# A change to a kernel

A Trainium2 kernel in raw Bass. Each change is traced through the code before it is run; then its result is given, and at the end why.

## The inputs

From the reference program:

~~~python
kernel_name = 'mk_prb_d1_jaxref_r8_58ccf2'
_drawn_inputs = setup_inputs
def setup_inputs(seed: int=0):
    np.random.seed(seed)
    _w = jnp.asarray
    def _L0_attn_setup():
        import jax, jax.numpy as jnp
        import numpy as np
        B, S, D = (2, 256, 256)
        N_HEADS, N_KV_HEADS = (16, 4)
        HEAD_DIM = D // N_HEADS
        def _apply_rope(xh, positions):
            Dh = xh.shape[-1]
            half = Dh // 2
            freqs = 1.0 / 10000.0 ** (jnp.arange(half, dtype=jnp.float32) / half)
            angles = positions[:, None].astype(jnp.float32) * freqs[None, :]
            cos, sin = (jnp.cos(angles), jnp.sin(angles))
            xp = xh.reshape(*xh.shape[:-1], half, 2)
            x0, x1 = (xp[..., 0], xp[..., 1])
            r0 = x0 * cos - x1 * sin
            r1 = x0 * sin + x1 * cos
            return jnp.stack([r0, r1], axis=-1).reshape(xh.shape)
        key = jax.random.key(seed)
        ks = jax.random.split(key, 5)
        x = jax.random.normal(ks[0], (B, S, D), dtype=jnp.float32)
        W_q = jax.random.normal(ks[1], (D, D), dtype=jnp.float32) * 0.02
        W_k = jax.random.normal(ks[2], (D, N_KV_HEADS * HEAD_DIM), dtype=jnp.float32) * 0.02
        W_v = jax.random.normal(ks[3], (D, N_KV_HEADS * HEAD_DIM), dtype=jnp.float32) * 0.02
        W_o = jax.random.normal(ks[4], (D, D), dtype=jnp.float32) * 0.02
        return {'x': x, 'W_q': W_q, 'W_k': W_k, 'W_v': W_v, 'W_o': W_o}
    _L0_attn_in = _L0_attn_setup()
    def _L0_ffn_setup():
        import jax, jax.numpy as jnp
        import numpy as np
        NUM_EXPERTS = 8
        TOP_K = 2
        HIDDEN = 256
        INTER = 256
        SWIGLU_LIMIT = 7.0
        BATCH, SEQ = (4, 256)
        key = jax.random.key(seed)
        k0, k1, k2, k3, k4 = jax.random.split(key, 5)
        x = jax.random.normal(k0, (BATCH, SEQ, HIDDEN), jnp.float32)
        Wr = jax.random.normal(k1, (HIDDEN, NUM_EXPERTS), jnp.float32) * 0.02
        Wg = jax.random.normal(k2, (NUM_EXPERTS, HIDDEN, INTER), jnp.float32) * 0.02
        Wu = jax.random.normal(k3, (NUM_EXPERTS, HIDDEN, INTER), jnp.float32) * 0.02
        Wd = jax.random.normal(k4, (NUM_EXPERTS, INTER, HIDDEN), jnp.float32) * 0.02
        return {'hidden_states': x, 'Wr': Wr, 'Wg': Wg, 'Wu': Wu, 'Wd': Wd}
    _L0_ffn_in = _L0_ffn_setup()
    _d = {'L0_attn_x': _L0_attn_in['x'], 'L0_attn_W_q': _L0_attn_in['W_q'], 'L0_attn_W_k': _L0_attn_in['W_k'], 'L0_attn_W_v': _L0_attn_in['W_v'], 'L0_attn_W_o': _L0_attn_in['W_o'], 'L0_ffn_Wr': _L0_ffn_in['Wr'], 'L0_ffn_Wg': _L0_ffn_in['Wg'], 'L0_ffn_Wu': _L0_ffn_in['Wu'], 'L0_ffn_Wd': _L0_ffn_in['Wd']}
    _x0 = _d['L0_attn_x']
    _d['L0_attn_x'] = jax.random.normal(jax.random.fold_in(jax.random.key(seed), 1), (2, 1024, 256), dtype=_x0.dtype)
    del _x0
    return _d
def setup_inputs(seed=0):
    import zlib
    import numpy as np
    out = dict(_drawn_inputs(seed))
    spreads = {}
    factors = {'L0_attn_W_q': 8.0,
     'L0_attn_W_k': 8.0,
     'L0_attn_W_v': 8.0,
     'L0_attn_W_o': 8.0,
     'L0_ffn_Wr': 5.458,
     'L0_ffn_Wg': 4.736,
     'L0_ffn_Wu': 4.683,
     'L0_ffn_Wd': 4.686}
    for name, (base, spread) in spreads.items():
        noise = np.random.default_rng([zlib.crc32(name.encode()), seed]).standard_normal(out[name].shape)
        drawn = base * np.exp(spread * noise) if base else spread * noise
        out[name] = jnp.asarray(drawn.astype(out[name].dtype))
    for name, factor in factors.items():
        out[name] = (out[name] * factor).astype(out[name].dtype)
    return out
~~~

## The kernel

This version passes the check below. Parts that the changes do not touch are left out, as marked.

~~~python
import math
from contextlib import ExitStack
import numpy as np
import concourse.bass as bass
from concourse import mybir
F32 = mybir.dt.float32
F32R = mybir.dt.float32r
BF16 = mybir.dt.bfloat16
I32 = mybir.dt.int32
U32 = mybir.dt.uint32
ALU = mybir.AluOpType
ACT = mybir.ActivationFunctionType
X_AXIS = mybir.AxisListType.X
P = 128
HD = 16
LN_EPS = 1e-5
CLAMP = 7.0
FAR = 3.0e38
def build(nc, x, w_q, w_k, w_v, w_o, w_r, w_g, w_u, w_d, cos_t, sin_t, out):
    B, S, D = x.shape
    C = D // P
    NH = w_q.shape[1] // HD
    KV = w_k.shape[1] // HD
    R = NH // KV
    E, _, F = w_g.shape
    NT = B * S // P
    ST_T = S // P
    G = B * KV
    HALF = S // 2
    KT = S // P
    QT = HALF // P
# ... lines 32 to 50 stand in the diff
        def sb(name, shape, dt=F32):
            return ctx.enter_context(nc.sbuf_tensor(name, shape, dt))
        def sem(name):
            return ctx.enter_context(nc.semaphore(name))
# ... lines 55 to 57 left out
        KC = KV // 2
        attn_t = big[:, 0:KC * B * S].rearrange("p (c t) -> p c t", c=KC)
        probs = [big[:, KC * B * S + i * R * HALF:KC * B * S + (i + 1) * R * HALF]
                 .rearrange("p (r q) -> p r q", r=R) for i in range(2)]
        xs = sb("xs", [P, NT, D])
        xn = sb("xn", [P, NT, D])
        xn_t = [sb(f"xn_t{k}", [P, C, HALF]) for k in range(2 * B)]
        wqk = sb("wqk", [P, C, (NH + KV) * HD])
        wvr = sb("wvr", [P, C, KV * HD + E])
# ... lines 67 to 76 stand in the diff
        std = [sb(f"std{h}", [P, TB]) for h in range(2)]
        rstd = [sb(f"rstd{h}", [P, TB]) for h in range(2)]
        neg_shift = [sb(f"neg_shift{h}", [P, TB]) for h in range(2)]
        eps = sb("eps", [P, 1])
        v_all = sb("v_all", [P, NT, KV * HD])
        ident = sb("ident", [P, P])
        earlier = sb("earlier", [P, P])
# ... lines 84 to 116 left out
        rows = [in_spare(i, D) for i in range(4)]
# ... lines 118 to 125 left out
        qs = [sb(f"qs{i}", [P, 2, HALF], F32R) for i in range(4)]
        ka = [sb(f"ka{p}", [P, 2, HALF], F32R) for p in range(2)]
        kb = [sb(f"kb{p}", [P, 2, HALF], F32R) for p in range(2)]
        ms = [sb(f"ms{p}", [P, 2, HALF], F32R) for p in range(2)]
        ones_r = sb("ones_r", [P, P], F32R)
        v_st = [sb(f"v_st{p}", [P, KT, 32]) for p in range(2)]
        mx = [sb(f"mx{h}", [P, R * QT, 2]) for h in range(2)]
        neg_mx = sb("neg_mx", [P, R * QT])
# ... lines 134 to 141 stand in the diff
        hot_tile = spare.bitcast(BF16)[:, 2 * NT * P:2 * NT * (P + SLOTS)].rearrange("p (n w) -> p n w", w=SLOTS)
        y_got = [rope_a[0][:, k * D:(k + 1) * D] for k in range(2)]
        fin = [rope_a[1 + i // 2][:, i % 2 * D:(i % 2 + 1) * D] for i in range(4)]
        bank = [ctx.enter_context(nc.psum_tensor(f"bank{i}", [P, 1024], F32)) for i in range(4)]
# ... lines 146 to 149 left out
        pj_ps = [[half_bank(i) for i in ((4, 5, 6) if k % 2 else (0, 1, 3))] for k in range(2 * B)]
# ... lines 151 to 159 left out
        mx_ps = [half_bank(4), half_bank(5), half_bank(6)]
        o_ps = half_bank(7)
        wo_ps = mx_ps
# ... lines 163 to 170 left out
        stacks_padded = sem("stacks_padded")
# ... lines 172 to 185 left out
        rope_done = sem("rope_done")
# ... lines 187 to 209 left out
        act_t_ready = sem("act_t_ready")
        y_ready = sem("y_ready")
        y_copied = sem("y_copied")
# ... lines 213 to 225 stand in the diff
        exp_done = sem("exp_done")
        products_done = sem("products_done")
        o_free = sem("o_free")
# ... lines 229 to 237 left out
        BLOCKS = 2 * B
        PARTS = [(k, 2) for k in range(BLOCKS - 1)] + [(k, m) for k in range(BLOCKS) for m in range(2)] + [(BLOCKS - 1, 2)]
        NP = len(PARTS)
        VECTOR_COS = (3, 5, 7)
        AHEAD = 2
# ... lines 243 to 249 stand in the diff
            if k == BLOCKS - 1:
                return pj_ps[k][m]
            return xn_t[k][:, m, :] if m < 2 else rope_hi[k][:, 0:HALF].bitcast(F32)
        def stored_before(q):
            return sum(32 if PARTS[o][1] < 2 else 64 for o in range(q % 3, q, 3))
        SHARED = 15
        def shared_with(t):
            n = t - (SLOTS - SHARED)
            return list(range(4 * STEPS * n // SHARED, 4 * STEPS * (n + 1) // SHARED))
        def out_tiles(n):
            return (range(0, KT), range(KT, KT + QT), range(KT + QT, NT))[n]
        def first_use(k):
            return 4 * k + (k > 0)
# ... lines 263 to 275 stand in the diff
            for k in range(2 * B):
                sp.dma_start(xs[:, k * TB:(k + 1) * TB, :], xt[:, k * TB:(k + 1) * TB, :]).then_inc(x_loaded[k], 16)
            wo_rows = w_o.rearrange("(r c s d) n -> r s d c n", r=R, s=2, d=HD)
            with sp.Fori(0, E) as e:
                for c in range(C):
                    sp.dma_start(wgu[:, e, c, 0:F], w_g[e, c * P:(c + 1) * P, :]).then_inc(experts_loaded, 16)
                    sp.dma_start(wgu[:, e, c, F:2 * F], w_u[e, c * P:(c + 1) * P, :]).then_inc(experts_loaded, 16)
                    sp.dma_start(wdn[:, e, c, :], w_d[e, c * P:(c + 1) * P, :]).then_inc(experts_loaded, 16)
            for r in range(R):
                for s in range(2):
                    sp.dma_start(wo_s[32 * r + HD * s:32 * r + HD * (s + 1), :, :], wo_rows[r, s]).then_inc(wo_loaded, 16)
            def store_part(q):
                k, m = PARTS[q]
                n, done = q % 3, qk_stored[q % 3]
                b, cols = k // 2, slice(k % 2 * HALF, (k % 2 + 1) * HALF)
                sp.wait_ge(lo_ready, q + 1)
                if m < 2:
                    q_rows = q_hl[b, 8 * m:8 * m + 8, :, cols].rearrange("n (s d) q -> s n d q", s=2)
                    sp.dma_start(q_rows[0], rope_hi[n][:, 0:HALF].bitcast(F32)).then_inc(done, 16)
                    sp.dma_start(q_rows[1], rope_lo[n][:, 0:HALF].bitcast(F32)).then_inc(done, 16)
                else:
                    for j, half in enumerate((rope_hi, rope_hi, rope_lo, rope_lo)):
                        sp.dma_start(k_st[b, :, HD * j:HD * (j + 1), k % 2, :],
                                     half[n][0:KV * HD, :].bitcast(F32)).then_inc(done, 16)
            def store_y(t, i):
                sp.wait_ge(y_copied, t + 1)
                sp.dma_start(rows_out[bass.ts(t, P), :], y_s[i]).then_inc(y_stored[i], 16)
            for q in range(NP):
# ... lines 304 to 306 left out
            for t in range(NP - 2, NP):
                store_y(t, t % 4)
            def load_q(g, h, i):
                b, kv = g // KV, g % KV
                src = q_hl[b].rearrange("(r k) d q -> k d r q", k=KV)[kv][:, :, h * HALF:(h + 1) * HALF]
                for s in range(2):
                    for j in range(2):
                        rows_from = STACK * s + 2 * HD * j
                        sp.dma_start(qs[i][rows_from:rows_from + 2 * HD, :, :].bitcast(F32),
# ... lines 316 to 328 stand in the diff
                        sp.dma_start(ms[i][row:row + 1, :, :].rearrange("o j (t c) -> o (j t) c", c=P).bitcast(F32),
                                     part[i][STEPS * s:STEPS * (s + 1), :].bitcast(F32)).then_inc(m_loaded[i], 16)
            for m in range(3):
                sp.wait_ge(qk_stored[m], stored_before(NP + m))
# ... lines 333 to 339 left out
            with sp.Fori(NP // 4, SLOTS // 4 - 2) as j:
                for i in range(4):
                    store_y(4 * j + i, i)
            for t in range(4 * (SLOTS // 4 - 2), SLOTS - 9):
# ... lines 344 to 350 stand in the diff
            def period(g, p, last):
                sp.wait_ge(st_ready, 2 * KT * 2 * g + 1)
                load_kb(g + 1, 1 - p)
                if not last:
                    sp.wait_ge(mx_scored, NI * (2 * g + 2) - 1)
# ... lines 356 to 362 stand in the diff
                        load_q(g + 2, h, 2 * p + h)
            with sp.Fori(0, G // 2 - 1) as j:
                for p in range(2):
                    period(2 * j + p, p, False)
            period(G - 2, 0, True)
            sp.wait_ge(mx_taken, taken(2 * G, 1))
            load_m(1)
            for t in range(NT):
                sp.wait_ge(fin_ready, t + 1)
                sp.dma_start(out_t[:, t, :], fin[t % 4]).then_inc(stored[t % 4], 16)
            for i in range(4):
                sp.wait_ge(stored[i], 16 * NT // 4)
        @block.gpsimd
        def _(pool):
# ... lines 377 to 398 left out
                pool.memset(v_st[p][:, :, HD + 1:], 0.0).then_inc(pool_made, 1)
                pool.memset(v_st[p][:, :, HD:HD + 1], 1.0).then_inc(pool_made, 1)
            pool.wait_ge(pool_made, 16)
# ... lines 402 to 409 stand in the diff
                    out=rows[t % 4], out_offset=None, in_=xn_d[:, :],
                    in_offset=bass.IndirectOffsetOnAxis(ap=token_of[:, t:t + 1], axis=0)).then_inc(rows_loaded[t % 4], 16)
            def times_cos(q):
                (k, m), n, rows_q = PARTS[q], q % 3, part_rows(q)
                if not vector_cos(q):
# ... lines 415 to 418 left out
                    pool.tensor_tensor(rope_a[n][0:rows_q, 0:HALF], projected(k, m)[0:rows_q, :],
                                       cos_s[0:rows_q, k % 2 * HALF:(k % 2 + 1) * HALF], ALU.mult).then_inc(cos_done, 1)
            def times_sin(q):
                (k, m), n, rows_q = PARTS[q], q % 3, part_rows(q)
                pool.wait_ge(swapped, q + 1)
                pool.tensor_tensor(rope_b[n][0:rows_q, :], rope_b[n][0:rows_q, :],
                                   sin_s[0:rows_q, k % 2 * HALF:(k % 2 + 1) * HALF], ALU.mult).then_inc(sin_done, 1)
# ... lines 426 to 432 left out
            pool.wait_ge(xn_stored, 16 * 2 * B)
# ... lines 434 to 438 left out
            for t in range(4, SLOTS):
# ... lines 440 to 442 left out
                if q < NP:
# ... lines 444 to 446 left out
            def stage_v(g, p):
                pool.tensor_copy(v_st[p][:, :, 0:HD],
                                 v_all[:, (g // KV) * ST_T:(g // KV + 1) * ST_T, (g % KV) * HD:(g % KV + 1) * HD]).then_inc(v_staged, 1)
            pool.wait_ge(vr_taken, 4 * B)
# ... lines 451 to 455 left out
            def mix_tile(t):
                for k in range(2):
                    pool.indirect_dma_start(
                        out=y_got[k][:, :], out_offset=None, in_=rows_out[:, :],
                        in_offset=bass.IndirectOffsetOnAxis(ap=place_i[:, k * NT + t:k * NT + t + 1], axis=0)
# ... lines 461 to 466 left out
                pool.tensor_tensor(y_got[0][:, :], y_got[0][:, :], y_got[1][:, :], ALU.add).then_inc(mix, 1)
                pool.wait_ge(mix, 4 * t + 3)
                pool.tensor_tensor(xs[:, t, :], xs[:, t, :], y_got[0][:, :], ALU.add).then_inc(mix, 1)
                pool.wait_ge(mix, 4 * t + 4)
            MIX_UNITS = 12
            for u in range(2 * G - 1):
# ... lines 473 to 481 left out
                if g % 2 and g < G - 1:
                    pool.wait_ge(attn_ready, g + h)
                    q0 = g // KV * S + h * HALF
                    pool.tensor_copy(attn_t[:, g % KV // 2, q0:q0 + HALF], o_t[h]).then_inc(o_t_free, 1)
                if h and g < G - 2:
# ... lines 487 to 489 left out
        def _(act):
            def by_chunk(w):
                return w.rearrange("(c p) n -> p c n", p=P)
            act.dma_start(wvr[:, :, 0:KV * HD], by_chunk(w_v)).then_inc(small_loaded, 16)
            act.dma_start(wvr[:, :, KV * HD:], by_chunk(w_r)).then_inc(small_loaded, 16)
# ... lines 495 to 498 left out
            def copy_columns(k):
                for c in range(C):
                    act.wait_ge(tr_ready, C * k + c + 1)
                    act.activation(xn_t[k][:, c, :], tr_ps[c], ACT.Copy).then_inc(xn_t_ready, 1)
# ... lines 503 to 506 left out
            for k in range(2 * B):
# ... lines 508 to 510 left out
                for j in range(TB // 2, TB):
                    last = act.activation(xn[:, k * TB + j, :], xs[:, k * TB + j, :], ACT.Identity,
                                          bias=neg_shift[k % 2][:, j:j + 1], scale=rstd[k % 2][:, j:j + 1])
# ... lines 514 to 516 left out
            copy_columns(2 * B - 1)
            act.wait_ge(diff_ready, 1)
            act.activation(gate_t[:, 1, :], gate_t[:, 0, :], ACT.Exp).then_inc(gate_exp, 1)
            for k in range(BLOCKS - 1):
                act.wait_ge(pj_ready, 3 * (k + 1))
                for m in range(3):
                    rows_m = (P, P, KV * HD)[m]
                    act.activation(projected(k, m)[0:rows_m, :], pj_ps[k][m][0:rows_m, :], ACT.Copy).then_inc(pj_copied, 1)
            act.wait_ge(hot_tile_ready, 1)
            act.activation(in_tile[:, :, 1, :], hot_tile, ACT.Copy, scale=partition_no[:, 0:1]).then_inc(in_tile_ready, 1)
            def high_part(q):
                n, rows_q = q % 3, part_rows(q)
                act.wait_ge(rope_done, q + 1)
                if q >= 3:
# ... lines 531 to 548 stand in the diff
                                   ACT.Copy).then_inc(rows_t_ready, 1)
                if not first:
# ... lines 551 to 557 stand in the diff
            for q in range(AHEAD - 1):
                high_part(q)
            for t in range(NP):
# ... lines 561 to 575 stand in the diff
                        act.wait_ge(products_done, s - 1)
                    for j in range(2):
# ... lines 578 to 590 stand in the diff
            for b in range(B):
                for h in range(2):
                    k = 2 * b + h
                    t0 = b * ST_T + h * TB
# ... lines 595 to 611 left out
                    for j in range(TB // 2):
                        last = nc.vector.tensor_scalar(xn[:, t0 + j, :], xs[:, t0 + j, :], mean_var[h][:, j, 0:1],
                                                       rstd[h][:, j:j + 1], ALU.subtract, ALU.mult)
                    last.then_inc(xn_ready, 1)
            for b in range(B):
                for h in range(2):
# ... lines 618 to 620 left out
                    vr = vr_ps[k][:, 0:TB * (KV * HD + E)].rearrange("p (t n) -> p t n", t=TB)
                    nc.vector.tensor_copy(v_all[:, t0:t0 + TB, :], vr[:, :, 0:KV * HD]).then_inc(vr_taken, 1)
                    nc.vector.tensor_copy(logits[:, t0:t0 + TB, :], vr[:, :, KV * HD:]).then_inc(vr_taken, 1)
# ... lines 624 to 629 left out
            dve.wait_ge(vr_taken, 4 * B)
            numbers = expert_no[:, 0:NT, :]
            def pick(lg, k):
                link(nc.vector.tensor_reduce(top[:, k, :], lg[:, :, :], X_AXIS, ALU.max))
                link(nc.vector.tensor_tensor(cand[:, :, :], lg[:, :, :],
                                             top[:, k, :].unsqueeze(2).to_broadcast([P, NT, E]), ALU.is_ge))
                link(nc.vector.scalar_tensor_tensor(cand[:, :, :], cand[:, :, :], -float(E), numbers,
                                                    ALU.mult, ALU.add))
                link(nc.vector.tensor_reduce(choice[:, k, :], cand[:, :, :], X_AXIS, ALU.min))
# ... lines 639 to 641 left out
            link(nc.vector.scalar_tensor_tensor(logits2[:, :, :], onehot[:, 0, :, :], -FAR, logits[:, :, :],
                                                ALU.mult, ALU.add))
            pick(logits2, 1)
            nc.vector.engine_nop().then_inc(choices_ready, 1)
            nc.vector.tensor_tensor(gate_t[:, 0, :], top[:, 1, :], top[:, 0, :], ALU.subtract).then_inc(diff_ready, 1)
# ... lines 647 to 649 left out
            src, step = 0, 1
            while step < 2 * NT:
                a, z = sums[src], sums[1 - src]
                nc.vector.tensor_copy(z[:, 0:step, :], a[:, 0:step, :])
                link(nc.vector.tensor_tensor(z[:, step:, :], a[:, step:, :], a[:, 0:2 * NT - step, :], ALU.add))
                src, step = 1 - src, 2 * step
            incl = sums[src]
            link(nc.vector.tensor_tensor(over[:, :, :], incl[:, 2 * NT - 1, :].unsqueeze(2).to_broadcast([P, E, NT]),
                                         limit[:, :, :], ALU.is_gt))
            link(nc.vector.reduce_sum(n_tiles[:, :], over[:, :, :], axis=X_AXIS))
            csrc, step = 1, 1
            while step < E:
                a, z = cum[csrc] if step > 1 else n_tiles, cum[1 - csrc]
                nc.vector.tensor_copy(z[:, 0:step], a[:, 0:step])
                link(nc.vector.tensor_tensor(z[:, step:], a[:, step:], a[:, 0:E - step], ALU.add))
                csrc, step = 1 - csrc, 2 * step
            ends = cum[csrc]
            link(nc.vector.tensor_tensor(n_tiles[:, :], ends[:, :], n_tiles[:, :], ALU.subtract))
            link(nc.vector.tensor_scalar(n_tiles[:, :], n_tiles[:, :], float(P), None, ALU.mult))
            link(nc.vector.tensor_tensor(totals[:, :, :].rearrange(flat), incl[:, :, :].rearrange(flat), total_ps, ALU.subtract))
            link(nc.vector.tensor_tensor(totals[:, :, :].rearrange(flat), totals[:, :, :].rearrange(flat),
                                         rank_ps, ALU.add))
            link(nc.vector.tensor_tensor(totals[:, :, :], totals[:, :, :],
                                         n_tiles[:, :].unsqueeze(1).to_broadcast([P, 2 * NT, E]), ALU.add))
            link(nc.vector.tensor_tensor(totals[:, :, :].rearrange(flat), totals[:, :, :].rearrange(flat),
                                         onehot[:, :, :, :].rearrange("p k t e -> p (k t e)"), ALU.mult))
            link(nc.vector.reduce_sum(place[:, :], totals[:, :, :], axis=X_AXIS))
# ... lines 677 to 681 left out
            dve.wait_ge(xn_stored, 16 * 2 * B)
            dve.wait_ge(tr_ready, C * 2 * B)
# ... lines 684 to 690 left out
                                        row_no[:, :].unsqueeze(1).to_broadcast([P, 8, P]), ALU.is_equal).then_inc(in_row_ready, 1)
            def rope_sum(q):
                if 1 <= q <= NP:
# ... lines 694 to 708 stand in the diff
                    dve.wait_ge(hi_ready, q - 1)
                    dve.wait_ge(rope_done, q - 1)
                    if q >= 5:
                        dve.wait_ge(qk_stored[n], stored_before(q - 2))
                    cols_q = part_cols(q - 2)
                    nc.vector.tensor_tensor(rope_lo[n][0:rows_q, 0:cols_q], rope_a[n][0:rows_q, 0:cols_q],
                                            rope_hi[n][0:rows_q, 0:cols_q].bitcast(F32), ALU.subtract).then_inc(lo_ready, 1)
                if q < NP:
                    (k, m), n, rows_q = PARTS[q], q % 3, part_rows(q)
# ... lines 718 to 721 left out
                    if q >= 3:
                        dve.wait_ge(rope_done, q - 2)
                    nc.vector.stream_shuffle(rope_b[n][0:rows_q, :], projected(k, m)[0:rows_q, :],
                                             [d ^ 1 for d in range(32)]).then_inc(swapped, 1)
                    if vector_cos(q):
                        dve.wait_ge(hi_ready, q - 2)
                        dve.wait_ge(lo_ready, q - 2)
                        nc.vector.tensor_tensor(rope_a[n][0:rows_q, 0:HALF], projected(k, m)[0:rows_q, :],
                                                cos_s[0:rows_q, k % 2 * HALF:(k % 2 + 1) * HALF], ALU.mult).then_inc(cos_done, 1)
# ... lines 731 to 733 left out
            link(nc.vector.reduce_sum(slot_e[:, :], slot_ge[:, :, :], axis=X_AXIS))
# ... lines 735 to 737 left out
            nc.vector.tensor_tensor(token_of[:, :], inverse_ps[:, SLOTS:], token_part[:, :], ALU.add).then_inc(tokens_ready, 1)
            dve.wait_ge(gate_exp, 1)
            link(nc.vector.tensor_scalar(gate_t[:, 2, :], gate_t[:, 1, :], 1.0, None, ALU.add))
            link(nc.vector.reciprocal(gate[:, 0, :], gate_t[:, 2, :]))
            nc.vector.tensor_tensor(gate[:, 1, :], gate_t[:, 1, :], gate[:, 0, :], ALU.mult).then_inc(gates_ready, 1)
# ... lines 743 to 761 stand in the diff
            def split_maxima(v, h, i, sent):
                dve.wait_ge(mx_scored, i)
                if sent is not None:
                    dve.wait_ge(m_loaded[h], sent)
                turned = mx_ps[TURN % 3][0:R * QT, 0:P]
                nc.vector.tensor_copy(m_hi[h][:, :], turned).then_inc(m_hi_ready, 1)
                dve.wait_ge(m_hi_ready, v + 1)
                nc.vector.tensor_tensor(m_lo[h][:, :], turned, m_hi[h][:, :].bitcast(F32), ALU.subtract).then_inc(mx_taken, 1)
            def first_max(n):
                v, k = n // (2 * STEPS), n // 2 % STEPS
                if n % 2 == 0:
                    take_a(v, v, k)
                else:
                    take_b(v, v, k)
                    if v and k == 0:
                        split_maxima(0, 0, scored(1, TURN), None)
                    if k == STEPS - 1:
                        join_maxima(v, v)
            def expert(t, i):
                dve.wait_ge(silu_ready, t + 1)
                nc.vector.tensor_scalar(act_g[i], act_g[i], CLAMP, -CLAMP, ALU.min, ALU.max).then_inc(clip_done, 1)
                dve.wait_ge(clip_done, t + 1)
                nc.vector.tensor_tensor(act_h[i], gu_ps[i][:, F:2 * F], act_g[i], ALU.mult).then_inc(act_ready, 1)
# ... lines 785 to 789 left out
            for t in range(NP):
                expert(t, t % 2)
# ... lines 792 to 795 left out
            with dve.Fori(NP // 4, (SLOTS - SHARED) // 4) as j:
                for i in range(4):
                    expert(4 * j + i, i % 2)
                    take_y(4 * j + i - 2, (i + 2) % 4, i % 2, 16 * (j - 1 if i < 2 else j))
            for t in range(SLOTS - SHARED, SLOTS):
                todo = shared_with(t)
                for n in todo[0:1]:
                    first_max(n)
                expert(t, t % 2)
# ... lines 805 to 809 left out
            def turn_output(u, first=False):
                dve.wait_ge(products_done, KT * (u + 1))
                if not first:
# ... lines 813 to 821 left out
            def group(g, p, first=False):
                for h in range(2):
                    u = 2 * g + h
                    begun = first and h == 0
                    for k in range(STEPS):
# ... lines 827 to 831 left out
                        if k == STEPS - 2 and p == h and not begun:
                            turn_back(g - 1 + h, 1 - h)
                        take_b(u + 2, h, k)
                        if k == 0:
                            split_maxima(u + 1, 1 - h, scored(u + 2, TURN), None if begun else 64 * (g + h))
                    turn_output(u, first and h == 0)
            for g in range(G - 1):
                group(g, g % 2, first=g == 0)
            u = 2 * G - 2
            join_maxima(u + 1, 1)
            invert_sums(u - 1)
            split_maxima(u + 1, 1, NI * (u + 2), 64 * (G - 1))
            def finish(n):
                for t in out_tiles(n):
# ... lines 846 to 848 left out
                    nc.vector.tensor_tensor(fin[t % 4], wo_ps[t % 3][:, 0:D], xs[:, t, :], ALU.add).then_inc(fin_ready, 1)
# ... lines 850 to 854 left out
            nc.vector.transpose(attn_t[:, KC - 1, (B - 1) * S:(B - 1) * S + HALF], o_n[0]).then_inc(attn_ready, 1)
# ... lines 856 to 862 left out
            nc.vector.transpose(attn_t[:, KC - 1, (B - 1) * S + HALF:B * S], o_n[1]).then_inc(attn_ready, 1)
            finish(2)
        @block.tensor
        def _(pe):
            mm = nc.tensor.matmul
# ... lines 868 to 879 left out
            for k in range(2 * B):
                if k < 2 * B - 1:
                    columns(k + 1)
                pe.wait_ge(xn_t_ready, C * (k + 1))
                for j in range(TB):
                    for c in range(C):
                        last = mm(vr_ps[k][:, j * NV:(j + 1) * NV], xn_t[k][:, c, j * P:(j + 1) * P], wvr[:, c, :],
                                  start=(c == 0), stop=(c == C - 1))
                last.then_inc(vr_ready, 1)
            def queries_keys(k, parts=(0, 1, 2)):
                for m in parts:
                    rows_m = (P, P, KV * HD)[m]
                    if k >= 2:
                        pe.wait_ge(pj_copied, 3 * (k - 2) + m + 1)
                    for c in range(C):
                        last = mm(pj_ps[k][m][0:rows_m, :], wqk[:, c, m * P:m * P + rows_m], xn_t[k][:, c, :],
                                  start=(c == 0), stop=(c == C - 1))
                    last.then_inc(pj_ready, 1)
            pe.wait_ge(vr_taken, 4 * B)
# ... lines 899 to 901 left out
            mm(rank_ps, earlier[:, :], hot, start=True, stop=True)
            mm(total_ps, ones[:, :], hot, start=True, stop=True).then_inc(counts_ready, 1)
            for k in range(1, 2 * B - 1):
                queries_keys(k)
            queries_keys(2 * B - 1, [0])
            pe.wait_ge(in_tile_ready, 2)
            for n in range(2 * NT):
                if n % 8 == 0:
                    pe.wait_ge(in_row_ready, n // 8 + 1)
                last = mm(inverse_ps, in_row[:, n, :], in_tile[:, n, :, :].rearrange("p s w -> p (s w)"),
                          start=(n == 0), stop=(n == 2 * NT - 1))
            last.then_inc(inverse_ready, 1)
            queries_keys(2 * B - 1, [1, 2])
            def score_first(v, q, p, k, ready=None):
                i, j, rows = first_use(k), k // QT, slice(k % QT * P, (k % QT + 1) * P)
# ... lines 917 to 923 stand in the diff
            def score_second(v, q, p, k, ready):
# ... lines 925 to 944 stand in the diff
                nc.tensor.transpose(mx_ps[TURN % 3][0:R * QT, 0:P], neg_mx[:, :], ident[:, :]).then_inc(mx_scored, 1)
            def first_max(n):
                v, k = n // (2 * STEPS), n // 2 % STEPS
                if n % (2 * STEPS) == 0:
                    pe.wait_ge(q_loaded[v], 64)
# ... lines 950 to 958 stand in the diff
            def expert_of(i):
                return pe.snap(expert_reg[i], min_val=0, max_val=E - 1)
            def to_columns(t, i):
                for c in range(C):
                    last = nc.tensor.transpose(xt_ps[i % 2][:, c * P:(c + 1) * P], rows[i][:, c * P:(c + 1) * P], ident[:, :])
                last.then_inc(xt_ready, 1)
            def gate_up(t, i):
                e = expert_of(i)
                pe.wait_ge(rows_t_ready, t + 1)
                for c in range(C):
                    last = mm(gu_ps[i % 2][:, :], rows_t[i % 2][:, c, :], wgu[:, e, c, :], start=(c == 0), stop=(c == C - 1))
# ... lines 970 to 977 left out
            def down(t, i, reused, y=None):
# ... lines 979 to 982 left out
                for c in range(C):
                    last = mm(y_ps[i % 2] if y is None else y, act_t[i % 2][:, c, :], wdn[:, e, c, :], start=(c == 0), stop=(c == C - 1))
                last.then_inc(y_ready, 1)
            def expert(t, i, loads, first=False, last=False, beside=()):
                def products(n):
                    for x in n:
                        first_max(x)
                gate_up(t, i)
                products(beside[0:1])
                if not last:
                    load_expert(t + 1, (i + 1) % 4)
                if not first:
                    act_columns(t - 1, i - 1, not isinstance(t, int) or t >= 2)
                if not last:
                    pe.wait_ge(rows_loaded[(i + 1) % 4], loads)
                    to_columns(t + 1, (i + 1) % 4)
                products(beside[1:2])
                if not isinstance(t, int) or t >= 2:
                    down(t - 2, (i - 2) % 4, not isinstance(t, int) or t >= 3)
                products(beside[2:])
# ... lines 1003 to 1006 left out
            to_columns(0, 0)
            for t in range(NP):
                expert(t, t % 4, 16 * ((t + 1) // 4 + 1), first=t == 0)
# ... lines 1010 to 1016 stand in the diff
            act_columns(SLOTS - 1, (SLOTS - 1) % 4)
            down(SLOTS - 2, (SLOTS - 2) % 4, True)
            down(SLOTS - 1, (SLOTS - 1) % 4, False, last_y_ps)
            def scores(q, v, p, kt, s, j):
# ... lines 1021 to 1023 left out
                half = [slice(STACK * i, STACK * (i + 1)) for i in range(2)]
                keys = slice(kt % QT * P, (kt % QT + 1) * P)
                for i in range(2):
                    mm(out[i], ones_r[half[i], :], ms[v][half[i], j, :], start=True, stop=False)
                for i in range(2):
                    last = mm(out[i], kb[p][half[i], kt // QT, keys], qs[q][half[i], j, :], start=False, stop=True)
                last.then_inc(st_ready, 1)
            def values(p, kt, s, u):
                pe.wait_ge(exp_done, 2 * (s + 1))
                if kt == 0:
                    pe.wait_ge(o_free, u + 1)
                for r in range(R):
                    last = mm(o_ps[32 * r:32 * (r + 1), :], v_st[p][:, kt, :], probs[kt % 2][:, r, :],
                              start=(kt == 0), stop=(kt == KT - 1))
                last.then_inc(products_done, 1)
            pe.wait_ge(kb_loaded[0], 32)
# ... lines 1040 to 1043 left out
            def project_tile(t, chunks):
                for c in chunks:
                    if c == 0:
                        if t >= 3:
                            pe.wait_ge(fin_ready, t - 2)
                        if t == 0:
                            pe.wait_ge(wo_loaded, 16 * 2 * R)
                            pe.wait_ge(o_t_free, 2 + 2 * (G - 2) // 2)
                            pe.wait_ge(mx_taken, taken(2 * G, 1))
                    if c == KC - 1 and t == KT:
                        pe.wait_ge(attn_ready, G - 1)
                    if c == KC - 1 and t == KT + QT:
                        pe.wait_ge(attn_ready, G)
                    last = mm(wo_ps[t % 3][:, 0:D], attn_t[:, c, t * P:(t + 1) * P], wo_s[:, c, :],
# ... lines 1058 to 1060 left out
            def project(n, kt):
                jobs = [(t, c) for t in out_tiles(n) for c in range(KC)]
                for t, c in jobs[len(jobs) * kt // KT:len(jobs) * (kt + 1) // KT]:
                    project_tile(t, [c])
            def group(g, p, last):
                for h in range(2):
                    u = 2 * g + h
                    ahead = 2 * (1 - p) + h
                    for kt in range(KT):
                        s = KT * u + kt
                        if not last:
                            if kt == 0:
                                pe.wait_ge(q_loaded[ahead], 64 * ((g - p) // 2 + p) + 64)
                                if h == 0:
                                    pe.wait_ge(ka_loaded[1 - p], 32 * ((g - p) // 2 + p) + 32)
                            score_first(u + 2, ahead, 1 - p, kt, before_first(u + 2, kt))
                        if last and h == 0 and kt == 0:
                            turn_maxima(u + 1, taken(u + 2, 0))
                        if kt == KT - 1 and h == 0:
                            pe.wait_ge(m_loaded[1], 64 * (g + 1))
                        if kt == KT - 1 and h == 1 and not last:
                            pe.wait_ge(kb_loaded[1 - p], 32 * ((g - p) // 2 + p) + 32)
                            pe.wait_ge(m_loaded[0], 64 * (g + 2))
                        for j in range(2):
                            if kt < KT - 1:
                                scores(2 * p + h, h, p, kt + 1, s + 1, j)
                            elif h == 0:
                                scores(2 * p + 1, 1, p, 0, s + 1, j)
                            elif not last:
                                scores(2 * (1 - p), 0, 1 - p, 0, s + 1, j)
# ... lines 1091 to 1097 stand in the diff
                            pe.wait_ge(v_staged, g + 1)
                        values(p, kt, s, u)
            with pe.Fori(0, G // 2 - 1) as j:
                for p in range(2):
                    group(2 * j + p, p, False)
            group(G - 2, 0, False)
            group(G - 1, 1, True)
# ... lines 1105 to 1120 left out
def kernel(**inputs):
# ... lines 1122 to 1127 left out
    args = [nc.dram_tensor(n, a.shape, F32, kind="ExternalInput").ap() for n, a in arrays.items()]
    out = nc.dram_tensor("out", arrays["in_L0_attn_x"].shape, F32, kind="ExternalOutput").ap()
# ... lines 1130 to 1132 left out
~~~

## The check

Each version is built for the chip and then run in the instruction-level simulator with its race detector on. The run must end, and the outputs must be finite and agree with the reference within bounds. A version can fail by a data race, a semaphore race, a deadlock, NaN or inf, wrong values, a read of memory that it has not written, or a refusal by the build. The simulator fills memory that was never written with NaN and refuses most reads of bytes that still belong to an earlier tile.

## Change 1, to the kernel above

~~~diff
--- before.py
+++ after.py
@@ -32,19 +32,18 @@
     TB = 4
     STACK = 4 * HD
     QUART = HALF // 2
-    KCOLS = HALF + QUART
     SLOTS = 2 * NT + E - 1
     STEPS = R // 2 * QT
     TURN = 4
     NI = 4 * STEPS + 1
-    NTAKEN = 3 * STEPS + 1
+    NTAKEN = 4 * STEPS + 1
     NV = KV * HD + E
     assert C == 2 and R == 4 and KT == 8 and QT == 4 and E == 8 and HALF == 512 and F == 256
     assert B == 2 and TB * P == HALF
     xt = x.rearrange("b (t p) d -> p (b t) d", p=P)
     out_t = out.rearrange("b (t p) d -> p (b t) d", p=P)
     q_hl = nc.dram_tensor("q_hl", [B, NH, 2 * HD, S], F32, kind="Internal").ap()
-    k_st = nc.dram_tensor("k_st", [B, KV, STACK, 2, KCOLS], F32, kind="Internal").ap()
+    k_st = nc.dram_tensor("k_st", [B, KV, STACK, 2, HALF], F32, kind="Internal").ap()
     xn_d = nc.dram_tensor("xn_d", [NT * P, D], F32, kind="Internal").ap()
     rows_out = nc.dram_tensor("rows_out", [SLOTS * P, D], F32, kind="Internal").ap()
     with ExitStack() as ctx:
@@ -67,10 +66,10 @@
         wo_s = sb("wo_s", [P, KV // 2, D])
         cos_s = sb("cos_s", [P, S])
         sin_s = sb("sin_s", [P, S])
-        rope_a = [sb(f"rope_a{m}", [P, KCOLS]) for m in range(3)]
+        rope_a = [sb(f"rope_a{m}", [P, HALF]) for m in range(3)]
         rope_b = [sb(f"rope_b{m}", [P, HALF]) for m in range(3)]
-        rope_hi = [sb(f"rope_hi{m}", [P, KCOLS], F32R) for m in range(3)]
-        rope_low = sb("rope_low", [P, 3, KCOLS], F32R)
+        rope_hi = [sb(f"rope_hi{m}", [P, HALF], F32R) for m in range(3)]
+        rope_low = sb("rope_low", [P, 3, HALF], F32R)
         rope_lo = [rope_low[:, m, :] for m in range(3)]
         stats = [sb(f"stats{h}", [P, TB, 6]) for h in range(2)]
         mean_var = [sb(f"mean_var{h}", [P, TB, 2]) for h in range(2)]
@@ -134,8 +133,6 @@
         m_hi = [sb(f"m_hi{h}", [R * QT, P], F32R) for h in range(2)]
         m_lo = [sb(f"m_lo{h}", [R * QT, P], F32R) for h in range(2)]
         rden = sb("rden", [P, HALF // 32])
-        gain = [xn_t[0][:, i, :] for i in range(2)]
-        larger = xn_t[1][:, 0, :]
         in_row = spare.bitcast(BF16)[:, 0:2 * NT * P].rearrange("p (n w) -> p n w", w=P)
         in_tile = rope_low[:, :, :].rearrange("p m q -> p (m q)").bitcast(BF16)[:, 0:2 * NT * 2 * SLOTS].rearrange(
             "p (n s w) -> p n s w", s=2, w=SLOTS)
@@ -213,13 +210,11 @@
         y_stored = [sem(f"y_stored{i}") for i in range(4)]
         q_loaded = [sem(f"q_loaded{i}") for i in range(4)]
         m_loaded = [sem(f"m_loaded{i}") for i in range(2)]
-        k_summed = sem("k_summed")
         ka_loaded = [sem(f"ka_loaded{p}") for p in range(2)]
         kb_loaded = [sem(f"kb_loaded{p}") for p in range(2)]
         v_staged = sem("v_staged")
         mx_scored = sem("mx_scored")
         mx_taken = sem("mx_taken")
-        gain_ready = sem("gain_ready")
         neg_mx_ready = sem("neg_mx_ready")
         m_hi_ready = sem("m_hi_ready")
         st_ready = sem("st_ready")
@@ -243,7 +238,7 @@
         def part_rows(q):
             return P if PARTS[q][1] < 2 else KV * HD
         def part_cols(q):
-            return HALF if PARTS[q][1] < 2 else KCOLS
+            return HALF if PARTS[q][1] < 2 else HALF
         def vector_cos(q):
             return PARTS[q][0] == BLOCKS - 1 or q in VECTOR_COS
         def projected(k, m):
@@ -263,13 +258,7 @@
         def scored(v, i):
             return NI * v + i + (1 if isinstance(v, int) and v == 0 and i < TURN else 0)
         def taken(v, n):
-            return NTAKEN * v + n - 1 + (1 if isinstance(v, int) and v == 0 and n < TURN else 0)
-        def took_a(k):
-            return 3 * k + (2 if k else 1)
-        def took_b1(k):
-            return took_a(k) + 1
-        def took_b0(k):
-            return took_a(k) + 2
+            return NTAKEN * v + n - 1 + (1 if isinstance(v, int) and v == 0 and n <= TURN else 0)
         block = ctx.enter_context(nc.Block())
         @block.sync
         def _(sp):
@@ -316,13 +305,13 @@
                                      src[:, s::2, :]).then_inc(q_loaded[i], 16)
             def load_ka(g, p):
                 src = k_st[g // KV, g % KV]
-                sp.dma_start(ka[p][0:STACK, :, :].bitcast(F32), src[:, :, QUART:KCOLS]).then_inc(ka_loaded[p], 16)
-                sp.dma_start(ka[p][STACK:P, :, :].bitcast(F32), src[:, :, 0:HALF]).then_inc(ka_loaded[p], 16)
+                for s in range(2):
+                    sp.dma_start(ka[p][STACK * s:STACK * (s + 1), :, :].bitcast(F32), src).then_inc(ka_loaded[p], 16)
             def load_kb(g, p):
                 src = k_st[g // KV, g % KV]
                 for s in range(2):
                     sp.dma_start(kb[p][STACK * s:STACK * (s + 1), :, :].bitcast(F32),
-                                 src[:, :, 0:HALF]).then_inc(kb_loaded[p], 16)
+                                 src).then_inc(kb_loaded[p], 16)
             def load_m(i):
                 for s in range(2):
                     for row, part in ((STACK * s, m_hi), (STACK * s + 1, m_lo)):
@@ -344,7 +333,7 @@
                 store_y(t, t % 4)
             for t in range(SLOTS - 9, SLOTS - 5):
                 store_y(t, t % 4)
-            sp.wait_ge(mx_taken, taken(1, TURN))
+            sp.wait_ge(mx_taken, taken(1, TURN + 1))
             load_m(0)
             for t in range(SLOTS - 5, SLOTS):
                 store_y(t, t % 4)
@@ -356,7 +345,7 @@
                     load_ka(g + 2, p)
                 for h in range(2):
                     u = 2 * g + h
-                    sp.wait_ge(mx_taken, taken(u + 2, TURN))
+                    sp.wait_ge(mx_taken, taken(u + 2, TURN + 1))
                     load_m(1 - h)
                     if not last:
                         sp.wait_ge(st_ready, 2 * KT * (u + 1))
@@ -402,8 +391,6 @@
             for m in ms:
                 pool.memset(m[:, :, :].bitcast(F32), 0.0).then_inc(stacks_padded, 1)
             pool.memset(ones_r[:, :].bitcast(F32), 1.0).then_inc(stacks_padded, 1)
-            for m in mx:
-                pool.memset(m[:, 0:STEPS, 1:2], -FAR).then_inc(stacks_padded, 1)
             pool.sem_inc(o_t_free, 2)
             def gather_rows(t):
                 pool.indirect_dma_start(
@@ -531,18 +518,9 @@
                     act.wait_ge(qk_stored[n], stored_before(q))
                 act.activation(rope_hi[n][0:rows_q, 0:part_cols(q)], rope_a[n][0:rows_q, 0:part_cols(q)],
                                ACT.Copy).then_inc(hi_ready, 1)
-            def take_gain(v, k):
-                i = first_use(k)
-                act.wait_ge(mx_scored, scored(v, i))
-                act.activation(gain[k % 2], mx_ps[i % 3], ACT.Relu).then_inc(gain_ready, 1)
-            def first_gains(items):
-                for n in items:
-                    if n % 2 == 0:
-                        take_gain(n // (2 * STEPS), n // 2 % STEPS)
-            def expert(t, i, first=False, last=False, beside=()):
+            def expert(t, i, first=False, last=False):
                 act.wait_ge(gu_ready, t + 1)
                 act.activation(act_g[i], gu_ps[i][:, 0:F], ACT.Silu).then_inc(silu_ready, 1)
-                first_gains(beside[0:1])
                 if not last:
                     act.wait_ge(xt_ready, t + 2)
                     act.activation(rows_t[1 - i].rearrange("p c n -> p (c n)"), xt_ps[1 - i],
@@ -551,7 +529,6 @@
                     act.wait_ge(ht_ready, t)
                     act.activation(act_t[1 - i].rearrange("p c n -> p (c n)"), ht_ps[1 - i],
                                    ACT.Copy).then_inc(act_t_ready, 1)
-                first_gains(beside[1:])
             act.wait_ge(xt_ready, 1)
             act.activation(rows_t[0].rearrange("p c n -> p (c n)"), xt_ps[0],
                            ACT.Copy).then_inc(rows_t_ready, 1)
@@ -561,15 +538,15 @@
                 expert(t, t % 2, first=t == 0)
                 if t + AHEAD - 1 < NP:
                     high_part(t + AHEAD - 1)
-            with act.Fori(NP // 2, (SLOTS - SHARED) // 2) as j:
+            with act.Fori(NP // 2, SLOTS // 2 - 1) as j:
                 for i in range(2):
                     expert(2 * j + i, i)
-            for t in range(SLOTS - SHARED, SLOTS):
-                expert(t, t % 2, last=t == SLOTS - 1, beside=shared_with(t))
+            for t in range(2 * (SLOTS // 2 - 1), SLOTS):
+                expert(t, t % 2, last=t == SLOTS - 1)
             act.wait_ge(ht_ready, SLOTS)
             act.activation(act_t[(SLOTS - 1) % 2].rearrange("p c n -> p (c n)"), ht_ps[(SLOTS - 1) % 2],
                            ACT.Copy).then_inc(act_t_ready, 1)
-            def exps(u, first=False, ahead=True):
+            def exps(u, first=False):
                 for kt in range(KT):
                     s = KT * u + kt
                     if not first or kt >= 2:
@@ -578,13 +555,9 @@
                         act.wait_ge(st_ready, 2 * s + j + 1)
                         act.activation(probs[kt % 2][:, 2 * j:2 * j + 2, :].rearrange("p r q -> p (r q)"),
                                        st_ps[j][:, :], ACT.Exp, scale=1.0 / math.sqrt(HD)).then_inc(exp_done, 1)
-                    if ahead:
-                        take_gain(u + 2, kt)
             exps(0, True)
-            with act.Fori(1, 2 * G - 2) as u:
+            with act.Fori(1, 2 * G) as u:
                 exps(u)
-            for u in range(2 * G - 2, 2 * G):
-                exps(u, ahead=False)
         @block.vector
         def _(dve):
             dve.sem_inc(o_free, 1)
@@ -694,15 +667,8 @@
                     n, rows_q = (q - 1) % 3, part_rows(q - 1)
                     dve.wait_ge(cos_done, q)
                     dve.wait_ge(sin_done, q)
-                    added = nc.vector.tensor_tensor(rope_a[n][0:rows_q, 0:HALF], rope_a[n][0:rows_q, 0:HALF],
-                                                    rope_b[n][0:rows_q, :], ALU.add)
-                    if PARTS[q - 1][1] < 2:
-                        added.then_inc(rope_done, 1)
-                    else:
-                        added.then_inc(k_summed, 1)
-                        dve.wait_ge(k_summed, sum(PARTS[o][1] == 2 for o in range(q)))
-                        nc.vector.tensor_tensor(rope_a[n][0:rows_q, HALF:KCOLS], rope_a[n][0:rows_q, 0:QUART],
-                                                rope_a[n][0:rows_q, QUART:HALF], ALU.subtract).then_inc(rope_done, 1)
+                    nc.vector.tensor_tensor(rope_a[n][0:rows_q, :], rope_a[n][0:rows_q, :],
+                                            rope_b[n][0:rows_q, :], ALU.add).then_inc(rope_done, 1)
             def rope_step(q):
                 if 2 <= q <= NP + 1:
                     n, rows_q = (q - 2) % 3, part_rows(q - 2)
@@ -743,19 +709,17 @@
             for q in range(1, AHEAD):
                 rope_sum(q)
                 rope_step(q)
+            def take(v, h, k, n):
+                i, part = first_use(k) + n, (0, 1, 1, 0)[n]
+                dve.wait_ge(mx_scored, scored(v, i))
+                nc.vector.reduce_max(mx[h][:, part * STEPS + k, n // 2:n // 2 + 1], mx_ps[i % 3],
+                                     axis=X_AXIS).then_inc(mx_taken, 1)
             def take_a(v, h, k):
-                i = first_use(k) + 1
-                dve.wait_ge(mx_scored, scored(v, i))
-                nc.vector.reduce_max(mx[h][:, STEPS + k, 0:1], mx_ps[i % 3], axis=X_AXIS).then_inc(mx_taken, 1)
+                for n in range(2):
+                    take(v, h, k, n)
             def take_b(v, h, k):
-                i = first_use(k) + 2
-                dve.wait_ge(mx_scored, scored(v, i))
-                nc.vector.reduce_max(mx[h][:, STEPS + k, 1:2], mx_ps[i % 3], axis=X_AXIS).then_inc(mx_taken, 1)
-                dve.wait_ge(mx_scored, scored(v, i + 1))
-                dve.wait_ge(gain_ready, STEPS * v + k + 1)
-                nc.vector.tensor_tensor_reduce(larger, mx_ps[(i + 1) % 3], gain[k % 2], scale=1.0, scalar=-FAR,
-                                               op0=ALU.add, op1=ALU.max,
-                                               accum_out=mx[h][:, k, 0:1]).then_inc(mx_taken, 1)
+                for n in range(2, 4):
+                    take(v, h, k, n)
             def join_maxima(v, h):
                 dve.wait_ge(mx_taken, taken(v, NTAKEN))
                 nc.vector.tensor_reduce(neg_mx[:, :], mx[h][:, :, :], X_AXIS, ALU.max, negate=True).then_inc(neg_mx_ready, 1)
@@ -917,7 +881,7 @@
                 if ready is not None:
                     pe.wait_ge(mx_taken, ready)
                 low, high = mx_ps[i % 3], mx_ps[(i + 1) % 3]
-                mm(low.rearrange("p (c n) -> p c n", c=2), qs[q][0:STACK, j, rows], ka[p][0:STACK, :, QUART:HALF],
+                mm(low.rearrange("p (c n) -> p c n", c=2), qs[q][0:STACK, j, rows], ka[p][0:STACK, :, 0:QUART],
                    start=True, stop=True).then_inc(mx_scored, 1)
                 mm(high.rearrange("p (c n) -> p c n", c=2), qs[q][STACK:P, j, rows], ka[p][STACK:P, :, 0:QUART],
                    start=True, stop=True).then_inc(mx_scored, 1)
@@ -925,20 +889,15 @@
                 i, j, rows = first_use(k) + 2, k // QT, slice(k % QT * P, (k % QT + 1) * P)
                 if ready is not None:
                     pe.wait_ge(mx_taken, ready)
-                pe.wait_ge(gain_ready, STEPS * v + k + 1)
                 high, low = mx_ps[i % 3], mx_ps[(i + 1) % 3]
                 mm(high.rearrange("p (c n) -> p c n", c=2), qs[q][STACK:P, j, rows], ka[p][STACK:P, :, QUART:HALF],
                    start=True, stop=True).then_inc(mx_scored, 1)
-                mm(low.rearrange("p (c n) -> p c n", c=2), qs[q][0:STACK, j, rows], ka[p][0:STACK, :, 0:QUART],
+                mm(low.rearrange("p (c n) -> p c n", c=2), qs[q][0:STACK, j, rows], ka[p][0:STACK, :, QUART:HALF],
                    start=True, stop=True).then_inc(mx_scored, 1)
             def before_first(v, k):
-                if k == 0:
-                    return taken(v, 0)
-                return taken(v, took_b0(0) if k == 1 else took_b1(k - 1))
+                return taken(v, first_use(k) - 1)
             def before_second(v, k):
-                if k == 0:
-                    return taken(v, 0)
-                return taken(v, TURN if k == 1 else took_b0(k - 1))
+                return taken(v, first_use(k) + 1)
             def turn_maxima(v, ready):
                 pe.wait_ge(neg_mx_ready, v + 1)
                 pe.wait_ge(mx_taken, ready)
@@ -950,9 +909,9 @@
                 if n % 2 == 0:
                     score_first(v, v, 0, k, before_first(v, k) if v or k else None)
                 else:
-                    score_second(v, v, 0, k, before_second(v, k) if v or k else None)
+                    score_second(v, v, 0, k, before_second(v, k))
                     if v and k == 0:
-                        turn_maxima(0, taken(1, took_a(0)))
+                        turn_maxima(0, taken(1, 2))
             expert_reg = [pe.alloc_register(f"expert{i}") for i in range(4)]
             def load_expert(t, i):
                 pe.reg_load(expert_reg[i], slot_ei[0:1, bass.ds(t, 1)])
@@ -1010,7 +969,7 @@
             with pe.Fori(NP // 4, (SLOTS - SHARED) // 4) as j:
                 for i in range(4):
                     expert(4 * j + i, i, 16 * (j + 1 + (i + 1) // 4))
-            pe.wait_ge(stacks_padded, 5)
+            pe.wait_ge(stacks_padded, 3)
             pe.wait_ge(ka_loaded[0], 32)
             for t in range(SLOTS - SHARED, SLOTS):
                 expert(t, t % 4, 16 * ((t + 1) // 4 + 1), last=t == SLOTS - 1, beside=shared_with(t))
@@ -1091,7 +1050,7 @@
                         if not last:
                             score_second(u + 2, ahead, 1 - p, kt, before_second(u + 2, kt))
                             if kt == 0:
-                                turn_maxima(u + 1, taken(u + 2, took_a(0)))
+                                turn_maxima(u + 1, taken(u + 2, 2))
                         if last:
                             project(h, kt)
                         if h == 0 and kt == 0:
~~~

### Trace

**1. Diff, hunk by hunk.**
- Constants: KCOLS removed, NTAKEN 3*STEPS+1 → 4*STEPS+1, DRAM `k_st` last dim 768 → 512.
- `rope_a`, `rope_hi`, `rope_low` narrow to 512; `gain`, `larger` removed (aliases of `xn_t`); semaphores `k_summed`, `gain_ready` removed.
- `part_cols` always HALF; `taken` uses `n <= TURN`; `took_*` removed.
- `load_ka` and `load_kb` take all of `src`; sync waits become `taken(.., TURN + 1)`.
- Pool: two `-FAR` memsets of `mx` removed.
- ACT: `take_gain` removed; tile loop and exps loop reshaped.
- DVE: `rope_sum` is one add; `take` replaces three reductions and the fused one.
- PE: ka slices swapped for low, `before_*` and turn thresholds changed, `stacks_padded` 5 → 3.

**2. Sizes.** B=2, S=1024: NT=16, G=8, SLOTS=39, STEPS=8, NI=33, NTAKEN=33, NP=3+8+1=12. Narrowed buffers: `y_got` and `fin` slice up to column 512, which fits. `in_tile` needs 2*16*2*39 = 2496 bf16 columns; `rope_low` gives 3*512*2 = 3072. SBUF use shrinks.

**3. Rope path.** Does every K column still get written before use? `rope_sum` adds 512 columns of `rope_b` (512 wide) into `rope_a`, with one `rope_done` increment per part, as `high_part` (`q + 1`) and `rope_step` expect. `rope_hi` and `rope_lo` are written over 0:512 for rows 0:64, and the store reads `half[n][0:KV * HD, :]`, 512 wide, into `k_st[..., k % 2, :]`, 512 wide. The two halves k%2 fill the tensor. Shapes match, and no consumer of the difference columns is left in print.

**4. ka contents.** Both partition halves now hold [64, 2, 512] of the same stack. Two DMAs give 32, the value awaited. Low reads rows 0:64, columns 0:256 then 256:512; high reads rows 64:128, the same two ranges. Each output is 2*256=512 fp32, exactly one 2 KiB bank. All 1024 keys are covered for both.

**5. mx layout.** `part = (0, 1, 1, 0)[n]`, last index `n // 2`. Item 0 is low → [k,0]; item 1 high → [8+k,0]; item 2 high → [8+k,1]; item 3 low → [k,1]. PE issues low, high, then high, low, so they agree. Over k=0..7 all 32 cells are written, so removing the `-FAR` fill leaves nothing unwritten for `join_maxima`.

**6. Counts of mx_scored and mx_taken.** Takes per v: 32 plus the previous turn's split, so 33, except v=0 with 32. Position 4 is the turn. taken(0,4)=4; taken(0,5) would be 4 as well, right because v=0 has no turn; taken(0,33)=32. For v=1, taken(1,n)=32+n. `join_maxima(0)` awaits 32, true after k=7. `scored(1,4)`=37: 32 + 5 increments. Load of m waits taken(1,5)=37, met only after the split, whose increment sits on the `m_lo` write; `m_hi` precedes it through `m_hi_ready`. The middle trip u=4: taken(6,5)=202 = 32+33*5+5. The end: 16*32+15=527 takes before the last split; `taken(2 * G, 0)`=527 and `taken(2 * G, 1)`=528. Final scored wait 33*16=528 = 512+16 transposes. These close exactly.

**7. Bank reuse.** Position i uses `mx_ps[i % 3]`, and 33 is a multiple of 3, so the rotation continues across v. Can PE overwrite a bank not yet read?
- score_first at i writes i, i+1, needing positions up to i-2, i.e. n=i-1: `first_use(k) - 1`. For k=0, n=-1: 33v-2, the previous v's position 31 taken, 32 possibly outstanding in bank 2, while banks 0 and 1 are written. Good.
- score_second k=0 writes banks 2 and 0; n=1 gives 33v, so position 32 and position 0 are taken.
- Turn writes bank 1 and waits n=2, position 1 taken.
- k=1: positions 5, 6 (banks 2, 0) wait n=4, positions 2, 3 taken; positions 7, 8 (banks 1, 2) wait n=6, which includes the turn's split. For v=0 that value is 5, and five takes exist by then.
- k=7: 29, 30 wait n=28; 31, 32 wait n=30.

No PE write meets a DVE read in one bank. ACT no longer reads the scores in these banks.

**8. Deadlock in the shared tiles.** 32 items over 15 tiles, two or three each. PE's first item in tile t needs DVE takes of tile t-1 only. Its second item needs at most the take of the first, which DVE does before `expert(t)`. Its third needs the second's, which follows silu of t, fed by `gate_up(t)` issued already. DVE lines 805-809 are left out; PE's `down(t - 2)` comes before its third item, so take_y in either order there does not block it. Item 17 (v=1, k=0, odd) is the first of tile 32: its turn waits `neg_mx_ready` 1 (item 15, tile 31) and taken(1,2)=34, produced by item 16 at the end of tile 31. Sync waits for 37 after storing tile 33; y buffers four deep need only older stores. No cycle.

**9. Steady groups.** PE at kt: score_first, scores of s+1, score_second (waits a take of this k's item 0), values. DVE does not need values until `turn_output(u)`, after all takes for u+2. After it PE's score_first(u+3, 0) needs only position 31 of u+2. DVE lines 827-831 are left out, but `take_a` keeps its name and arguments. Join writes `neg_mx` again only after the earlier split, which waited for the transpose.

**10. ACT loops.** Fori(6, 18) covers tiles 12..35, then range(36, 39) covers 36, 37, 38 with `last` at 38. Parity i equals t%2. exps: 0, then Fori(1, 16) gives 1..15. All sixteen remain, each waiting on `products_done` as before.

**11. Removed waits and the pad count.** Remaining increments in print: two `ms` memsets and one for `ones_r`, total 3, matching the wait. The `ms` DMA is ordered after the memsets through PE's wait, then scoring, then `mx_taken`. Any unseen wait on `stacks_padded` cannot be judged. Every printed wait on `gain_ready` or `k_summed` is gone.

**12. Legality and hazards of new reads.** `reduce_max` on DVE has one PSUM input and writes SBUF fp32, which the engine tables allow. The Trainium skill's DVE page warns that a same-engine read-after-write needs a semaphore: join waits taken(v, 33), covering all writes of `mx[h]`. `rope_step`'s read of `rope_a` waits `rope_done`.

**13. Weighing.** The riskiest new access is the matmul into the bank of the preceding round with the new threshold `taken(v, first_use(k) - 1)`, where one slot may be outstanding; the rotation by three with 33 positions closes it. Row maxima are now direct, so values should match. No fault is found; the forecast is a pass, with some doubt left for unseen lines.

Verdict before the run: it passes the check (chance of passing: 93 in 100).

### Result

The version passed the check. It also gave the right result on a Trainium2 chip.

## Why change 1 passed

A near version failed with a data race:

~~~text
PsumBankConflict: PSUM bank conflict (core 0): DVE READ(bank2) and the earlier PE WRITE(bank2) both use PSUM bank 4, partitions 0-31, and nothing orders them: the earlier instruction is PE instruction #320 and engine DVE is only synchronized with PE instructions through #313.
Prior Instruction I-4175 :  PE Matmult out=[dt.float32@bank2_set:[[1024, 128], [1, 512]]] in=[dt.float32r@ka0_set+256:[[1024, 64], [512, 2], [1, 256]], dt.float32r@qs0_set:[[1024, 64], [1, 128]]] start_tensor_calc=True stop_tensor_calc=True tile_size=(64, 128) tile_position=(0, 0)  update:S[mx_scored]++1
[cut]
~~~

From that version to this one:

~~~diff
--- before.py
+++ after.py
@@ -910,5 +910,5 @@
                     score_first(v, v, 0, k, before_first(v, k) if v or k else None)
                 else:
-                    score_second(v, v, 0, k, before_second(v, k) if v or k else None)
+                    score_second(v, v, 0, k, before_second(v, k))
                     if v and k == 0:
                         turn_maxima(0, taken(1, 2))
~~~

The tightest place is the first `score_second`, v=0, k=0. It writes positions 2 and 3. Position 3 lands in `mx_ps[0]`, the bank of position 0, which DVE now reads through `take`.

The near version passed `before_second(v, k) if v or k else None`, so this call had no wait on `mx_taken`. Before the change, `pe.wait_ge(gain_ready, STEPS * v + k + 1)` kept PE behind ACT's read of that bank, and the change removes that line. The unconditional `before_second(v, k)` replaces it. `taken(0, 1)` is 0 + 1 - 1 + 1 = 1, so PE waits for the take of position 0.

The message fits. The PE write reads `ka0_set+256`, rows 0-63, with `qs0_set`. That is the low product over `QUART:HALF`. The `qs0_set` read starts at column 0, so k=0, and the repair adds a wait only at v=0, k=0, so this is position 3 of v=0. It goes to PSUM bank 4, as `mx_ps = [half_bank(4), ...]` suggests. DVE was synchronized only through PE #313, while the write was #320.

The PSUM page states that two engines on one bank and quadrant at once collide, reads included. For later v and k the wait was present in both versions. With three banks rotating and 33 positions per v, each threshold covers the position three earlier.

The trace in hindsight. The forecast was right; step 7 decided it, but its check missed the tightest case. It says of `score_second` at k=0 "n=1 gives 33v". At v=0 that would be 0, a wait that guards nothing. `taken(0, 1)` is 1, from the term added for `n <= TURN`. The formula holds from v=1 on. Step 7 never tried v=0, k=0 there, which is where the near version raced, and step 13 named the `score_first` threshold as riskiest instead. Step 1 also miscounts: `take` replaces two `reduce_max` calls and the fused `tensor_tensor_reduce`, not three reductions and the fused one. Nothing later rests on that count.

Steps 8 and 9 rested partly on left-out DVE lines, and step 11 left unseen waits on `stacks_padded` open. The pass settles these for the simulator, and the correct chip result agrees.

To carry over. When a change moves a PSUM read to another engine and drops the semaphore that held the writer back, evaluate the replacement wait at the very first trip, where a condition such as `if v or k else None` may skip it although the bank is already being reused.
